# A change to a kernel

A Trainium2 kernel in Tile for eight cores. Each change is traced through the code before it is run; then its result is given, and at the end why.

## The inputs

From the reference program:

~~~python
kernel_name = 'mk_vit_tower_d1_tok_img1024_r4_73d1cf'
~~~

The reference program's inputs, by name, type and shape, before any split over the cores:

~~~text
x: bfloat16 [16, 3, 256, 256]
L0_tok_scharr: bfloat16 [2, 1, 3, 3]
L0_attn_w_qkv: bfloat16 [3072, 256]
L0_attn_w_out: bfloat16 [256, 1024]
L0_ffn_sim_matrix: bfloat16 [256, 16]
L0_ffn_gates: bfloat16 [16]
L0_ffn_q_proj: bfloat16 [16, 256, 128]
L0_ffn_k_proj: bfloat16 [16, 256, 128]
L0_ffn_v_proj: bfloat16 [16, 256, 128]
L0_ffn_o_proj: bfloat16 [16, 128, 256]
~~~

## The kernel

This version passes the check below.

~~~python
import math
import ml_dtypes
import numpy as np
import concourse.bass as bass
import concourse.tile as tile
from concourse import mybir
BF = mybir.dt.bfloat16
F32 = mybir.dt.float32
F32R = mybir.dt.float32r
A = mybir.AluOpType
AF = mybir.ActivationFunctionType
AX = mybir.AxisListType.X
PSUM = bass.MemoryType.PSUM
NI = 2
GRAY = (0.2989, 0.587, 0.114)
def input_shard_spec():
    return {"x": (("core_a", "core_b", "hbm"), None, None, None)}
def _tables():
    p = np.arange(128)
    j = p % 32
    inv = 1.0 / 10000.0 ** (2.0 * j / 64.0)
    ang = (np.arange(256, dtype=np.float32)[None, :] * inv[:, None].astype(np.float32)).astype(np.float32)
    cos, sin = np.cos(ang), np.sin(ang)
    rope = np.concatenate([cos, -sin, sin], axis=1).astype(np.float32)
    mask = np.zeros((128, 320), np.float32)
    c1 = np.arange(128)[None, :] - p[:, None]
    c0 = np.arange(192)[None, :] - p[:, None]
    mask[:, 0:128] = (c1 >= 0) & (c1 <= 64)
    mask[:, 128:320] = (c0 >= 0) & (c0 <= 64)
    diag = np.zeros((128, 3, 130), np.float32)
    for dy in range(3):
        diag[p, dy, p + 2 - dy] = 1.0
    return rope, mask, diag.reshape(128, 390)
def kernel(tc, ins, outs):
    nc = tc.nc
    out = outs[0]
    x_d, sch_d = ins["x"], ins["L0_tok_scharr"]
    wqkv_d, wout_d = ins["L0_attn_w_qkv"], ins["L0_attn_w_out"]
    sim_d, gates_d = ins["L0_ffn_sim_matrix"], ins["L0_ffn_gates"]
    rope_np, mask_np, diag_np = _tables()
    bf = ml_dtypes.bfloat16
    rope_t = nc.inline_tensor(rope_np.astype(bf), name="rope_tab")
    mask_t = nc.inline_tensor(mask_np.astype(bf), name="mask_tab")
    diag_t = nc.inline_tensor(np.concatenate([diag_np, np.eye(128)], axis=1).astype(bf), name="diag_tab")
    with (
        tc.tile_pool(name="const", bufs=1) as cp,
        tc.tile_pool(name="work", bufs=2) as wp,
        tc.tile_pool(name="small", bufs=4) as sp,
        tc.tile_pool(name="ps_s", bufs=1, space=PSUM) as pS,
        tc.tile_pool(name="ps_a", bufs=2, space=PSUM) as pA,
        tc.tile_pool(name="ps_b", bufs=2, space=PSUM) as pB,
        tc.tile_pool(name="ps_f", bufs=2, space=PSUM) as pF,
    ):
        ectx = tc.tile_pool(name="early", bufs=1)
        ep = ectx.__enter__()
        xin = [ep.tile([128, 2, 3, 256], BF, name=f"x{i}") for i in range(NI)]
        def loadx(i, r, eng):
            eng.dma_start(out=xin[i][:, r, :, :], in_=x_d[i, :, r * 128:(r + 1) * 128, :].rearrange("c p w -> p c w"))
        sch = cp.tile([128, 18], BF, name="sch")
        diag = cp.tile([128, 518], BF, name="diag")
        warm = cp.tile([128, 512], BF, name="warm")
        nc.gpsimd.memset(warm[:], 0.0)
        wj = cp.tile([128, 1], F32, name="wj")
        nc.scalar.activation(out=wj[:], in_=warm[:, 0:1], func=AF.Exp)
        wps = pF.tile([128, 512], F32, name="mm")
        for _ in range(15):
            nc.tensor.matmul(wps[:], lhsT=warm[:, 0:128], rhs=warm[:], start=True, stop=True)
        nc.sync.dma_start(out=diag[:], in_=diag_t[:, :])
        nc.sync.dma_start(out=sch[:], in_=sch_d[:, :, :, :].rearrange("o i a b -> (o i a b)").partition_broadcast(128))
        loadx(0, 0, nc.sync)
        loadx(0, 1, nc.sync)
        sim = cp.tile([128, 2, 16], BF, name="sim")
        nc.sync.dma_start(out=sim[:], in_=sim_d[:, :].rearrange("(p a) e -> p a e", a=2))
        gts = cp.tile([128, 16], BF, name="gts")
        nc.sync.dma_start(out=gts[:], in_=gates_d[:].partition_broadcast(128))
        idb = diag[:, 390:518]
        wnat = ep.tile([128, 24, 256], BF, name="wnat")
        for q in range(3):
            nc.sync.dma_start(out=wnat[:, q * 8:(q + 1) * 8, :], in_=wqkv_d[q * 1024:(q + 1) * 1024, :].rearrange("(b p) c -> p b c", p=128))
        rope = cp.tile([128, 3, 256], BF, name="rope")
        nc.sync.dma_start(out=rope[:].rearrange("p a b -> p (a b)"), in_=rope_t[:, :])
        mask = cp.tile([128, 320], BF, name="mask")
        nc.sync.dma_start(out=mask[:], in_=mask_t[:, :])
        for r in range(2):
            loadx(1, r, nc.sync)
        wonat = ep.tile([128, 2, 1024], BF, name="wonat")
        nc.sync.dma_start(out=wonat[:], in_=wout_d[:, :].rearrange("(b p) c -> p b c", p=128))
        mw = []
        for nm in ("q", "k", "v"):
            t = cp.tile([128, 16, 2, 128], BF, name=f"mw{nm}")
            nc.sync.dma_start(out=t[:].rearrange("p e a h -> p e (a h)"), in_=ins[f"L0_ffn_{nm}_proj"][:, :, :].rearrange("e (p a) h -> p e (a h)", a=2))
            mw.append(t)
        ow = cp.tile([128, 16, 256], BF, name="ow")
        nc.sync.dma_start(out=ow[:], in_=ins["L0_ffn_o_proj"][:, :, :].rearrange("e h c -> h e c"))
        mh = cp.tile([128, 16], F32, name="mh")
        nc.gpsimd.memset(mh[:], -0.5)
        zbs = []
        for o in range(2):
            zb = ep.tile([128, 3, 384], F32R, name=f"zb{o}")
            nc.gpsimd.memset(zb[:, :, 0:127].bitcast(F32), 0.0)
            nc.gpsimd.memset(zb[:, :, 257:384].bitcast(F32), 0.0)
            zbs.append(zb)
        grays = []
        for i in range(NI):
            g = ep.tile([128, 2, 258], F32R, name=f"gray{i}")
            nc.gpsimd.memset(g[:, :, 0:1].bitcast(F32), 0.0)
            nc.gpsimd.memset(g[:, :, 257:258].bitcast(F32), 0.0)
            grays.append(g)
        pt = []
        for b in range(4):
            t = cp.tile([128, 2, 384], BF, name=f"pt{b}")
            nc.gpsimd.memset(t[:, :, 320:384], 0.0)
            pt.append(t)
        vt = []
        for i in range(NI):
            t = cp.tile([128, 2, 16, 65], BF, name=f"vt{i}")
            nc.gpsimd.memset(t[:, :, :, 64:65], 1.0)
            vt.append(t)
        onesf = cp.tile([128, 128], F32, name="onesf")
        nc.gpsimd.memset(onesf[:], 1.0)
        idf = cp.tile([128, 128], F32, name="idf")
        nc.gpsimd.tensor_copy(idf[:], idb)
        s18 = cp.tile([128, 18], F32, name="s18")
        nc.vector.tensor_scalar(out=s18[:], in0=sch[:], scalar1=0.5, scalar2=None, op0=A.mult)
        def bands(o):
            for dx in range(3):
                k = o * 3 + dx
                sc = [s18[:, o * 9 + dy * 3 + dx:o * 9 + dy * 3 + dx + 1] for dy in range(3)]
                t1 = sp.tile([128, 130], F32, name="bt1")
                nc.scalar.activation(out=t1[:], in_=diag[:, 0:130], func=AF.Copy, scale=sc[0])
                t2 = sp.tile([128, 130], F32, name="bt2")
                nc.vector.scalar_tensor_tensor(out=t2[:], in0=diag[:, 130:260], scalar=sc[1], in1=t1[:], op0=A.mult, op1=A.add)
                nc.vector.scalar_tensor_tensor(out=zbs[o][:, dx, 127:257], in0=diag[:, 260:390], scalar=sc[2], in1=t2[:], op0=A.mult, op1=A.add)
        snr = cp.tile([128, 2, 16], F32R, name="snr")
        sig = cp.tile([128, 16], F32, name="sig")
        def router_consts():
            simq = sp.tile([128, 2, 16], F32, name="simq")
            nc.vector.tensor_tensor(out=simq[:], in0=sim[:], in1=sim[:], op=A.mult)
            cs = pF.tile([128, 16], F32, name="mm")
            for cc in range(2):
                nc.tensor.matmul(cs[:], lhsT=onesf[:], rhs=simq[:, cc, :], start=cc == 0, stop=cc == 1)
            csx = sp.tile([128, 16], F32, name="csx")
            nc.vector.tensor_scalar(out=csx[:], in0=cs[:], scalar1=1e-24, scalar2=None, op0=A.max)
            csr = sp.tile([128, 16], F32, name="csr")
            nc.gpsimd.tensor_tensor(out=csr[:], in0=csx[:], in1=mh[:], op=A.pow)
            nc.vector.tensor_tensor(out=snr[:], in0=sim[:], in1=csr[:].unsqueeze(1).to_broadcast([128, 2, 16]), op=A.mult)
            sg = sp.tile([128, 16], F32, name="sg")
            nc.scalar.activation(out=sg[:], in_=gts[:], func=AF.Exp, scale=-1.0)
            sg1 = sp.tile([128, 16], F32, name="sg1")
            nc.vector.tensor_scalar(out=sg1[:], in0=sg[:], scalar1=1.0, scalar2=None, op0=A.add)
            nc.vector.reciprocal(out=sig[:], in_=sg1[:])
        def gray(i):
            xi, g = xin[i], grays[i]
            g0 = ep.tile([128, 2, 256], F32, name="g0", bufs=2)
            nc.scalar.mul(g0[:], xi[:, :, 0, :], GRAY[0])
            g1 = ep.tile([128, 2, 256], F32, name="g1", bufs=2)
            nc.vector.scalar_tensor_tensor(out=g1[:], in0=xi[:, :, 1, :], scalar=GRAY[1], in1=g0[:], op0=A.mult, op1=A.add)
            nc.vector.scalar_tensor_tensor(out=g[:, :, 1:257], in0=xi[:, :, 2, :], scalar=GRAY[2], in1=g1[:], op0=A.mult, op1=A.add)
        def conv(i, pool):
            g = grays[i]
            ab = ep.tile([128, 2, 2, 256], F32, name="ab", bufs=2)
            for o in range(2):
                e = pool.tile([128, 2, 256], F32, name="mm")
                for dx in range(3):
                    nc.tensor.matmul(e[:, :, :], lhsT=zbs[o][:, dx, 128:256], rhs=g[:, :, dx:dx + 256], start=dx == 0, stop=False)
                for dx in range(3):
                    nc.tensor.matmul(e[:, 0, :], lhsT=zbs[o][:, dx, 0:128], rhs=g[:, 1, dx:dx + 256], start=False, stop=False)
                    nc.tensor.matmul(e[:, 1, :], lhsT=zbs[o][:, dx, 256:384], rhs=g[:, 0, dx:dx + 256], start=False, stop=dx == 2)
                nc.scalar.activation(out=ab[:, o, :, :], in_=e[:, :, :], func=AF.Abs)
            h = cp.tile([128, 2, 256], F32, name=f"h{i}")
            nc.vector.tensor_tensor(out=h[:], in0=ab[:, 0], in1=ab[:, 1], op=A.add)
            return h
        def stats(h, r, mv):
            st = sp.tile([128, 6], F32, name="st")
            nc.vector.bn_stats(out=st[:], in_=h[:, r, :])
            nc.vector.bn_aggr(out=mv[:, r, :], in_=st[:])
        def ln1(i, h, pool):
            mv = sp.tile([128, 2, 2], F32, name="mv")
            for r in range(2):
                stats(h, r, mv)
            vv = sp.tile([128, 2], F32, name="vv")
            nc.vector.tensor_scalar(out=vv[:], in0=mv[:, :, 1], scalar1=1.0 + 1e-6, scalar2=1e-11, op0=A.mult, op1=A.add)
            rs = sp.tile([128, 2], F32, name="rs")
            nc.gpsimd.tensor_tensor(out=rs[:], in0=vv[:], in1=mh[:, 0:2], op=A.pow)
            xn = wp.tile([128, 2, 256], BF, name="xn")
            for r in range(2):
                nc.vector.tensor_scalar(out=xn[:, r, :], in0=h[:, r, :], scalar1=mv[:, r, 0:1], scalar2=rs[:, r:r + 1], op0=A.subtract, op1=A.mult)
            tp = pool.tile([128, 2, 256], BF, name="mm")
            for r in range(2):
                for cc in range(2):
                    nc.tensor.transpose(tp[:, cc, r * 128:(r + 1) * 128], xn[:, r, cc * 128:(cc + 1) * 128], idb)
            xT = cp.tile([128, 2, 256], BF, name=f"xT{i}")
            nc.vector.tensor_copy(xT[:], tp[:])
            return xT
        wT = cp.tile([128, 2, 3072], BF, name="wT")
        woT = cp.tile([128, 8, 256], BF, name="woT")
        def evac(k, dst, src):
            if k % 2 == 0:
                nc.vector.tensor_copy(dst, src)
            else:
                nc.scalar.copy(dst, src)
        def wtrans(q):
            for cc in range(2):
                tp = pF.tile([128, 8, 128], BF, name="mm")
                for b in range(8):
                    nc.tensor.transpose(tp[:, b, :], wnat[:, q * 8 + b, cc * 128:(cc + 1) * 128], idb)
                if q == 2:
                    for u in range(2):
                        evac(cc, wT[:, cc, q * 1024 + u * 512:q * 1024 + (u + 1) * 512], tp[:, u * 4:(u + 1) * 4, :].rearrange("p a b -> p (a b)"))
                else:
                    for hf in range(2):
                        evac(cc, wT[:, cc, q * 1024:(q + 1) * 1024].rearrange("p (g h j d) -> p h g j d", h=2, j=4, g=4)[:, hf],
                             tp[:].rearrange("p (g b) (j h d) -> p h g (b j) d", j=2, h=2, g=4)[:, hf])
        def wotrans():
            for u in range(2):
                tp = pF.tile([128, 4, 256], BF, name="mm")
                for b in range(4):
                    for cc in range(2):
                        nc.tensor.transpose(tp[:, b, cc * 128:(cc + 1) * 128], wonat[:, cc, (u * 4 + b) * 128:(u * 4 + b + 1) * 128], idb)
                for v in range(2):
                    evac(u, woT[:, u * 4 + v * 2:u * 4 + v * 2 + 2, :], tp[:, v * 2:v * 2 + 2, :])
        def vproj(i, xT, pool):
            V = vt[i]
            for kb in range(2):
                for u in range(2):
                    vp = pool.tile([128, 512], F32, name="mm")
                    for cc in range(2):
                        nc.tensor.matmul(vp[:], lhsT=xT[:, cc, kb * 128:(kb + 1) * 128], rhs=wT[:, cc, 2048 + u * 512:2048 + (u + 1) * 512], start=cc == 0, stop=cc == 1)
                    nc.scalar.copy(V[:, kb, u * 8:(u + 1) * 8, 0:64], vp[:].rearrange("p (a b) -> p a b", a=8))
        hs, xTs = [None] * NI, [None] * NI
        bands(0)
        gray(0)
        bands(1)
        hs[0] = conv(0, pA)
        router_consts()
        wtrans(0)
        wtrans(1)
        xTs[0] = ln1(0, hs[0], pB)
        wtrans(2)
        npt = [0]
        def proj_qk(i, g):
            xT = xTs[i]
            raw = wp.tile([128, 2, 2, 256], BF, name="raw")
            for w in range(2):
                qp = pA.tile([128, 2, 256], F32, name="mm")
                for hf in range(2):
                    for cc in range(2):
                        lh = wT[:, cc, w * 1024 + g * 256 + hf * 128:w * 1024 + g * 256 + hf * 128 + 128]
                        nc.tensor.matmul(qp[:, hf, :], lhsT=lh, rhs=xT[:, cc, :], start=cc == 0, stop=cc == 1)
                nc.scalar.copy(raw[:, w], qp[:])
            t1 = wp.tile([128, 2, 2, 256], BF, name="rt1")
            nc.vector.tensor_tensor(out=t1[:].rearrange("p w h t -> p (w h) t"), in0=raw[:].rearrange("p w h t -> p (w h) t"), in1=rope[:, 0:1, :].to_broadcast([128, 4, 256]), op=A.mult)
            t2 = wp.tile([128, 2, 2, 256], BF, name="rt2")
            nc.vector.tensor_tensor(out=t2[:], in0=raw[:, :, ::-1, :], in1=rope[:, 1:3, :].unsqueeze(1).to_broadcast([128, 2, 2, 256]), op=A.mult)
            qk = wp.tile([128, 2, 2, 256], BF, name="qk")
            nc.vector.tensor_tensor(out=qk[:], in0=t1[:], in1=t2[:], op=A.add)
            return qk
        def att(i, g, qk):
            V, aT = vt[i], aTs[i]
            aos = []
            for u in range(2):
                S = pS.tile([128, 2, 512], F32, name="S")
                for blk in range(2):
                    for hf in range(2):
                        for jj in range(2):
                            j = 2 * u + jj
                            pr = slice(32 * j, 32 * j + 32)
                            if blk == 0:
                                nc.tensor.matmul(S[:, jj, 128:320], lhsT=qk[pr, 1, hf, 0:128], rhs=qk[pr, 0, hf, 0:192], start=hf == 0, stop=hf == 1)
                            else:
                                nc.tensor.matmul(S[:, jj, 0:128], lhsT=qk[pr, 1, hf, 128:256], rhs=qk[pr, 0, hf, 128:256], start=hf == 0, stop=hf == 1)
                P = pt[npt[0] % 4]
                npt[0] += 1
                nc.scalar.activation(out=P[:, :, 0:320], in_=S[:, :, 0:320], func=AF.Exp, scale=0.125)
                nc.vector.tensor_tensor(out=P[:, :, 0:320], in0=P[:, :, 0:320], in1=mask[:].unsqueeze(1).to_broadcast([128, 2, 320]), op=A.mult)
                pv = pB.tile([128, 2, 2, 65], F32, name="mm")
                for jj in range(2):
                    hd = g * 4 + u * 2 + jj
                    nc.tensor.matmul(pv[:, 0, jj, :], lhsT=P[:, jj, 128:256], rhs=V[:, 0, hd, :], start=True, stop=True)
                    nc.tensor.matmul(pv[:, 1, jj, :], lhsT=P[:, jj, 256:384], rhs=V[:, 0, hd, :], start=True, stop=False)
                    nc.tensor.matmul(pv[:, 1, jj, :], lhsT=P[:, jj, 0:128], rhs=V[:, 1, hd, :], start=False, stop=True)
                rd = sp.tile([128, 2, 2], F32, name="rd")
                nc.vector.reciprocal(out=rd[:], in_=pv[:, :, :, 64])
                ao = wp.tile([128, 2, 2, 64], BF, name="ao", bufs=4)
                nc.vector.tensor_tensor(out=ao[:], in0=pv[:, :, :, 0:64], in1=rd[:].unsqueeze(3).to_broadcast([128, 2, 2, 64]), op=A.mult)
                aos.append(ao)
            tp = pB.tile([128, 2, 256], BF, name="mm")
            for u in range(2):
                for qb in range(2):
                    nc.tensor.transpose(tp[:, u, qb * 128:(qb + 1) * 128], aos[u][:, qb].rearrange("p a b -> p (a b)"), idb)
            nc.scalar.copy(aT[:, g * 2:g * 2 + 2, :], tp[:])
        def oproj(i, aT, pool):
            h1 = cp.tile([128, 2, 256], F32, name=f"h1{i}")
            for qb in range(2):
                op_ = pool.tile([128, 256], F32, name="mm")
                for b in range(8):
                    nc.tensor.matmul(op_[:], lhsT=aT[:, b, qb * 128:(qb + 1) * 128], rhs=woT[:, b, :], start=b == 0, stop=b == 7)
                nc.vector.tensor_tensor(out=h1[:, qb, :], in0=op_[:], in1=hs[i][:, qb, :], op=A.add)
            return h1
        aTs = [wp.tile([128, 8, 256], BF, name="aT") for _ in range(NI)]
        qk = {}
        qk[0, 0] = proj_qk(0, 0)
        vproj(0, xTs[0], pB)
        qk[0, 1] = proj_qk(0, 1)
        att(0, 0, qk[0, 0])
        qk[0, 2] = proj_qk(0, 2)
        att(0, 1, qk[0, 1])
        gray(1)
        hs[1] = conv(1, pF)
        qk[0, 3] = proj_qk(0, 3)
        att(0, 2, qk[0, 2])
        wotrans()
        xTs[1] = ln1(1, hs[1], pF)
        ectx.__exit__(None, None, None)
        lctx = tc.tile_pool(name="late", bufs=2, reuse_waits="tile")
        lp_ = lctx.__enter__()
        fin = cp.tile([128, NI * 2, 256], BF, name="fin")
        def router(i, h1, T):
            mv = sp.tile([128, 2, 2], F32, name="mv")
            for r in range(2):
                stats(h1, r, mv)
            ve = sp.tile([128, 2], F32, name="ve")
            nc.vector.tensor_scalar(out=ve[:], in0=mv[:, :, 1], scalar1=1e-5, scalar2=None, op0=A.add)
            r2 = sp.tile([128, 2], F32, name="r2")
            nc.gpsimd.tensor_tensor(out=r2[:], in0=ve[:], in1=mh[:, 0:2], op=A.pow)
            xl = wp.tile([128, 2, 256], F32, name="xl")
            for r in range(2):
                nc.vector.tensor_scalar(out=xl[:, r, :], in0=h1[:, r, :], scalar1=mv[:, r, 0:1], scalar2=r2[:, r:r + 1], op0=A.subtract, op1=A.mult)
            n2 = sp.tile([128, 2], F32, name="n2")
            nc.vector.tensor_tensor(out=n2[:], in0=r2[:], in1=r2[:], op=A.mult)
            n3 = sp.tile([128, 2], F32, name="n3")
            nc.vector.scalar_tensor_tensor(out=n3[:], in0=mv[:, :, 1], scalar=256.0, in1=n2[:], op0=A.mult, op1=A.mult)
            n4 = sp.tile([128, 2], F32, name="n4")
            nc.vector.tensor_scalar(out=n4[:], in0=n3[:], scalar1=1e-24, scalar2=None, op0=A.max)
            iv = sp.tile([128, 2], F32, name="iv")
            nc.gpsimd.tensor_tensor(out=iv[:], in0=n4[:], in1=mh[:, 0:2], op=A.pow)
            tp = T("t").tile([128, 2, 256], F32, name="mm")
            for r in range(2):
                for cc in range(2):
                    nc.tensor.transpose(tp[:, cc, r * 128:(r + 1) * 128], xl[:, r, :].rearrange("p (c a) -> p c a", a=2)[:, :, cc], idf[:])
            xr = wp.tile([128, 2, 256], F32R, name="xr")
            nc.vector.tensor_copy(xr[:], tp[:])
            xb = wp.tile([128, 2, 256], BF, name="xb")
            nc.scalar.copy(xb[:], tp[:])
            lp = T("t").tile([128, 2, 16], F32, name="mm")
            for r in range(2):
                for cc in range(2):
                    nc.tensor.matmul(lp[:, r, :], lhsT=xr[:, cc, r * 128:(r + 1) * 128], rhs=snr[:, cc, :], start=cc == 0, stop=cc == 1)
            lg = sp.tile([128, 2, 16], F32, name="lg")
            t8 = sp.tile([128, 2, 8], F32, name="t8")
            for r in range(2):
                nc.vector.scalar_tensor_tensor(out=lg[:, r, :], in0=lp[:, r, :], scalar=iv[:, r:r + 1], in1=sig[:], op0=A.mult, op1=A.subtract)
                nc.vector.max(out=t8[:, r, :], in_=lg[:, r, :])
            gm = sp.tile([128, 2], F32, name="gm")
            nc.vector.tensor_scalar(out=gm[:], in0=t8[:, :, 0], scalar1=0.0, scalar2=None, op0=A.max)
            ina = sp.tile([128, 2], F32, name="ina")
            nc.vector.tensor_scalar(out=ina[:], in0=t8[:, :, 0], scalar1=0.0, scalar2=None, op0=A.is_le)
            df = sp.tile([128, 2, 16], F32, name="df")
            for r in range(2):
                nc.vector.tensor_scalar(out=df[:, r, :], in0=lg[:, r, :], scalar1=0.0, scalar2=gm[:, r:r + 1], op0=A.max, op1=A.subtract)
            ex = sp.tile([128, 2, 16], F32, name="ex")
            nc.scalar.activation(out=ex[:], in_=df[:], func=AF.Exp)
            fb = sp.tile([128, 2, 16], F32, name="fb")
            for r in range(2):
                nc.vector.tensor_scalar(out=fb[:, r, :], in0=lg[:, r, :], scalar1=t8[:, r, 1:2], scalar2=ina[:, r:r + 1], op0=A.is_ge, op1=A.mult)
            mk = sp.tile([128, 2, 16], F32, name="mk")
            nc.vector.scalar_tensor_tensor(out=mk[:], in0=lg[:], scalar=0.0, in1=fb[:], op0=A.is_gt, op1=A.max)
            em = sp.tile([128, 2, 16], F32, name="em")
            nc.vector.tensor_tensor(out=em[:], in0=ex[:], in1=mk[:], op=A.mult)
            se = sp.tile([128, 2], F32, name="se")
            nc.vector.tensor_reduce(out=se[:], in_=em[:], axis=AX, op=A.add)
            ri = sp.tile([128, 2], F32, name="ri")
            nc.vector.reciprocal(out=ri[:], in_=se[:])
            wb = sp.tile([128, 2, 16], BF, name="wb")
            nc.vector.tensor_tensor(out=wb[:], in0=em[:], in1=ri[:].unsqueeze(2).to_broadcast([128, 2, 16]), op=A.mult)
            return xb, wb
        def moe(i, h1, xb, wb, T, send):
            WB = lp_.tile([128, 16, 256], BF, name="WB")
            zs = [lp_.tile([128, 8, 2, 256], BF, name="zz", bufs=4) for _ in range(2)]
            accs = {}
            def proj(w, e):
                if w not in accs:
                    accs[w] = T(f"acc{w}").tile([128, 256], F32, name="mm")
                for cc in range(2):
                    nc.tensor.matmul(accs[w][:], lhsT=mw[w][:, e, cc, :], rhs=zs[e // 8][:, e % 8, cc, :], start=e == 0 and cc == 0, stop=e == 15 and cc == 1)
            qkT = [None] * 3
            def pevac(w):
                qkT[w] = wp.tile([128, 256], F32R if w < 2 else BF, name=f"qk{w}")
                nc.scalar.copy(qkT[w][:], accs[w][:])
            both = T("two")
            for e2 in range(8):
                bp = T("bp").tile([128, 2, 256], F32, name="mm")
                for ee in range(2):
                    for r in range(2):
                        e = e2 * 2 + ee
                        nc.tensor.matmul(bp[:, ee, r * 128:(r + 1) * 128], lhsT=wb[:, r, e:e + 1].to_broadcast([128, 128]), rhs=idb, start=True, stop=True)
                nc.scalar.copy(WB[:, e2 * 2:e2 * 2 + 2, :], bp[:])
                for ee in range(2):
                    e = e2 * 2 + ee
                    nc.vector.tensor_tensor(out=zs[e // 8][:, e % 8], in0=xb[:], in1=WB[:, e:e + 1, :].to_broadcast([128, 2, 256]), op=A.mult)
                    if both:
                        proj(0, e)
                        proj(1, e)
            yield
            for w in range(3):
                if w == 2 or not both:
                    for e in range(16):
                        proj(w, e)
                pevac(w)
            yield
            sc = 1.0 / math.sqrt(128.0)
            Ss, Ps, rss, PTs, oTs = [], [], [], [], []
            for r in range(2):
                S = T("t").tile([128, 256], F32, name="mm")
                nc.tensor.matmul(S[:], lhsT=qkT[0][:, r * 128:(r + 1) * 128], rhs=qkT[1][:], start=True, stop=True)
                Ss.append(S)
            for r in range(2):
                mx = sp.tile([128, 1], F32, name="mx")
                nc.vector.tensor_reduce(out=mx[:], in_=Ss[r][:], axis=AX, op=A.max)
                nb = sp.tile([128, 1], F32, name="nb")
                nc.vector.tensor_scalar(out=nb[:], in0=mx[:], scalar1=-sc, scalar2=None, op0=A.mult)
                P = wp.tile([128, 256], BF, name="P")
                su = sp.tile([128, 1], F32, name="su")
                nc.scalar.activation(out=P[:], in_=Ss[r][:], func=AF.Exp, scale=sc, bias=nb[:], accum_out=su[:])
                rs = sp.tile([128, 1], F32, name="rsu")
                nc.vector.reciprocal(out=rs[:], in_=su[:])
                Ps.append(P)
                rss.append(rs)
            tv = T("t").tile([128, 2, 128], BF, name="mm")
            for kb in range(2):
                nc.tensor.transpose(tv[:, kb, :], qkT[2][:, kb * 128:(kb + 1) * 128], idb)
            vv = wp.tile([128, 2, 128], BF, name="vv2")
            nc.vector.tensor_copy(vv[:], tv[:])
            for r in range(2):
                tp2 = T("t").tile([128, 2, 128], BF, name="mm")
                for kb in range(2):
                    nc.tensor.transpose(tp2[:, kb, :], Ps[r][:, kb * 128:(kb + 1) * 128], idb)
                PT = wp.tile([128, 2, 128], BF, name="PT")
                nc.vector.tensor_copy(PT[:], tp2[:])
                op2 = T("t").tile([128, 128], F32, name="mm")
                for kb in range(2):
                    nc.tensor.matmul(op2[:], lhsT=vv[:, kb, :], rhs=PT[:, kb, :], start=kb == 0, stop=kb == 1)
                oT = wp.tile([128, 128], BF, name="oT")
                nc.vector.tensor_copy(oT[:], op2[:])
                oTs.append(oT)
            yield
            oe = lp_.tile([128, 16, 256], BF, name="oe", tag="zz", bufs=4)
            for r in range(2):
                rc = slice(r * 128, (r + 1) * 128)
                for u in range(4):
                    nc.vector.tensor_tensor(out=oe[:, u * 4:u * 4 + 4, rc], in0=WB[:, u * 4:u * 4 + 4, rc], in1=oTs[r][:].unsqueeze(1).to_broadcast([128, 4, 128]), op=A.mult)
                f = T("f").tile([128, 256], F32, name="mm")
                for e in range(16):
                    nc.tensor.matmul(f[:], lhsT=oe[:, e, rc], rhs=ow[:, e, :], start=e == 0, stop=e == 15)
                nc.vector.scalar_tensor_tensor(out=fin[:, i * 2 + r, :], in0=f[:], scalar=rss[r][:], in1=h1[:, r, :], op0=A.mult, op1=A.add)
                send(i, r)
        class Banks:
            def __init__(self, table):
                self.table, self.n = table, {}
            def __call__(self, key):
                seq = self.table.get(key, self.table["t"])
                if not isinstance(seq, list):
                    return seq
                self.n[key] = self.n.get(key, -1) + 1
                return seq[self.n[key] % len(seq)]
        T0 = Banks({"t": [pF], "two": False})
        T1 = Banks({"t": [pA, pB], "acc0": [pA], "acc1": [pA], "acc2": [pB], "bp": [pB], "two": True})
        every = [cp.tile([128, 8, 2 * 256], BF, name="ev0"), cp.tile([128, 8, 256], BF, name="ev1"), cp.tile([128, 8, 256], BF, name="ev2")]
        ov = out[:, :, :].rearrange("(s i) (t p) c -> i p s t c", i=NI, p=128)
        with tc.collective(replica_groups=[list(range(8))], shared_outs=[e[:] for e in every], sems=3) as cc_:
            def send(i, r):
                if i == 0 and r == 0:
                    return
                k = 0 if i == 0 else 1 + r
                src = fin[:, 0:2, :].rearrange("p a c -> p (a c)") if i == 0 else fin[:, 2 + r, :]
                n = cc_.remote_dma_broadcast_einops(every[k][:], src, remote_sem=cc_.sems[k], repeat="R p f -> S p R f")
                cc_.wait_inc(cc_.sems[k], n, acquire=[every[k][:]])
                if i == 0:
                    for t in range(2):
                        nc.sync.dma_start(out=ov[0][:, :, t, :], in_=every[0][:, :, t * 256:(t + 1) * 256])
                else:
                    nc.sync.dma_start(out=ov[1][:, :, r, :], in_=every[k][:])
            att(0, 3, qk[0, 3])
            h10 = oproj(0, aTs[0], pB)
            xb0, wb0 = router(0, h10, T0)
            qk[1, 0] = proj_qk(1, 0)
            vproj(1, xTs[1], pB)
            qk[1, 1] = proj_qk(1, 1)
            att(1, 0, qk[1, 0])
            m0 = moe(0, h10, xb0, wb0, T0, send)
            next(m0)
            qk[1, 2] = proj_qk(1, 2)
            att(1, 1, qk[1, 1])
            qk[1, 3] = proj_qk(1, 3)
            att(1, 2, qk[1, 2])
            att(1, 3, qk[1, 3])
            h11 = oproj(1, aTs[1], pB)
            xb1, wb1 = router(1, h11, T1)
            m1 = moe(1, h11, xb1, wb1, T1, send)
            next(m1)
            next(m0)
            next(m0)
            next(m1)
            next(m1)
            list(m0)
            list(m1)
        lctx.__exit__(None, None, None)
~~~

## The check

Each version is built for the chip and then run in the instruction-level simulator with its race detector on. The run must end, and the outputs must be finite and agree with the reference within bounds. A version can fail by a data race, a semaphore race, a deadlock, NaN or inf, wrong values, a read of memory that it has not written, or a refusal by the build. The simulator fills memory that was never written with NaN and refuses most reads of bytes that still belong to an earlier tile. Tile gives a tile its slot at its first write; tiles of one tag take their slots in the order in which the code first writes them, while other ready work may be reordered; a deadlock over slots is found when the kernel is built. The race detector takes semaphore waits and drains, with what follows from them, as order. Queue order serves between TensorE's matmuls and transposes, except in the row-tile case below; on another engine it does not order a compute instruction's write after an earlier compute instruction's read, whatever the distance. It also counts as data races, when nothing orders them, two engines on one PSUM bank and 32-partition quadrant, reads included; two matmuls from different row tiles of one tiling mode into one bank and quadrant; and two Pool instructions in which different Q7 cores both read or both write the same 16 partitions, the cores being counted from each operand's start partition. A wait on an engine's compute instruction covers its earlier compute instructions. Most reads of SBUF or PSUM bytes last written under another tensor's name are refused, padding included.

## Change 1, to the kernel above

~~~diff
--- before.py
+++ after.py
@@ -126,9 +126,9 @@
             for dx in range(3):
                 k = o * 3 + dx
                 sc = [s18[:, o * 9 + dy * 3 + dx:o * 9 + dy * 3 + dx + 1] for dy in range(3)]
-                t1 = sp.tile([128, 130], F32, name="bt1")
+                t1 = ep.tile([128, 130], F32, name="bt1", bufs=3)
                 nc.scalar.activation(out=t1[:], in_=diag[:, 0:130], func=AF.Copy, scale=sc[0])
-                t2 = sp.tile([128, 130], F32, name="bt2")
+                t2 = ep.tile([128, 130], F32, name="bt2", bufs=3)
                 nc.vector.scalar_tensor_tensor(out=t2[:], in0=diag[:, 130:260], scalar=sc[1], in1=t1[:], op0=A.mult, op1=A.add)
                 nc.vector.scalar_tensor_tensor(out=zbs[o][:, dx, 127:257], in0=diag[:, 260:390], scalar=sc[2], in1=t2[:], op0=A.mult, op1=A.add)
         snr = cp.tile([128, 2, 16], F32R, name="snr")
@@ -252,7 +252,7 @@
             nc.vector.tensor_tensor(out=t1[:].rearrange("p w h t -> p (w h) t"), in0=raw[:].rearrange("p w h t -> p (w h) t"), in1=rope[:, 0:1, :].to_broadcast([128, 4, 256]), op=A.mult)
             t2 = wp.tile([128, 2, 2, 256], BF, name="rt2")
             nc.vector.tensor_tensor(out=t2[:], in0=raw[:, :, ::-1, :], in1=rope[:, 1:3, :].unsqueeze(1).to_broadcast([128, 2, 2, 256]), op=A.mult)
-            qk = wp.tile([128, 2, 2, 256], BF, name="qk")
+            qk = wp.tile([128, 2, 2, 256], BF, name="qk", bufs=3)
             nc.vector.tensor_tensor(out=qk[:], in0=t1[:], in1=t2[:], op=A.add)
             return qk
         def att(i, g, qk):
@@ -302,15 +302,18 @@
         qk[0, 0] = proj_qk(0, 0)
         vproj(0, xTs[0], pB)
         qk[0, 1] = proj_qk(0, 1)
+        gray(1)
+        hs[1] = conv(1, pF)
         att(0, 0, qk[0, 0])
+        xTs[1] = ln1(1, hs[1], pF)
         qk[0, 2] = proj_qk(0, 2)
         att(0, 1, qk[0, 1])
-        gray(1)
-        hs[1] = conv(1, pF)
         qk[0, 3] = proj_qk(0, 3)
         att(0, 2, qk[0, 2])
+        qk[1, 0] = proj_qk(1, 0)
+        att(0, 3, qk[0, 3])
+        vproj(1, xTs[1], pF)
         wotrans()
-        xTs[1] = ln1(1, hs[1], pF)
         ectx.__exit__(None, None, None)
         lctx = tc.tile_pool(name="late", bufs=2, reuse_waits="tile")
         lp_ = lctx.__enter__()
@@ -480,25 +483,21 @@
                         nc.sync.dma_start(out=ov[0][:, :, t, :], in_=every[0][:, :, t * 256:(t + 1) * 256])
                 else:
                     nc.sync.dma_start(out=ov[1][:, :, r, :], in_=every[k][:])
-            att(0, 3, qk[0, 3])
+            qk[1, 1] = proj_qk(1, 1)
             h10 = oproj(0, aTs[0], pB)
+            att(1, 0, qk[1, 0])
             xb0, wb0 = router(0, h10, T0)
-            qk[1, 0] = proj_qk(1, 0)
-            vproj(1, xTs[1], pB)
-            qk[1, 1] = proj_qk(1, 1)
-            att(1, 0, qk[1, 0])
-            m0 = moe(0, h10, xb0, wb0, T0, send)
-            next(m0)
             qk[1, 2] = proj_qk(1, 2)
             att(1, 1, qk[1, 1])
             qk[1, 3] = proj_qk(1, 3)
             att(1, 2, qk[1, 2])
             att(1, 3, qk[1, 3])
             h11 = oproj(1, aTs[1], pB)
+            m0 = moe(0, h10, xb0, wb0, T0, send)
             xb1, wb1 = router(1, h11, T1)
             m1 = moe(1, h11, xb1, wb1, T1, send)
+            next(m0)
             next(m1)
-            next(m0)
             next(m0)
             next(m1)
             next(m1)
~~~

### Trace

1. The diff, hunk by hunk.
 - `bands`: `bt1` and `bt2` move from pool `small` (4 slots) to `early` (3 slots each). The shape stays [128, 130] F32.
 - `proj_qk`: tag `qk` in `work` goes from 2 slots to 3.
 - Main sequence: `gray(1)` and `conv(1, pF)` move before `att(0, 0)`, and `ln1(1)` moves after it. `proj_qk(1, 0)`, `att(0, 3)` and `vproj(1, xTs[1], pF)` move before `wotrans` and the exit of `early`. `vproj(1)` uses pF instead of pB.
 - Collective block: `qk[1, 1]` and `att(1, 0)` are moved. `m0 = moe(...)` and its first `next(m0)` move after `oproj(1)`. One of the later `next(m0)` lines disappears.

2. Space. Growth in the early phase: `qk` adds 2048 bytes per partition. `bt1`/`bt2` padded to 544 leave `small` as 8 × 544 = 4352 and enter `early` as 6 × 544 = 3264. The net is +960.
 - `const`: about 98112 (projection weights 24576, `ow` 8192, `wT` 12288, `ev*` 16384, `vt` 8320, `pt` 6144 and the rest).
 - `work`: 49664, with `qk` at 6144.
 - `small`: 1888 × 4 = 7552.
 - `early`: x 6144, `wnat` 12288, `wonat` 4096, `zb` 9216, gray 4160, `g0`/`g1` 8192, `ab` 8192, `bt` 3264 = 55552.
 - The sum is 210880 against about 208 KiB, so about 2 KiB remains. The late pool holds 16384 + 32768 = 49152, less than `early`. PSUM is unchanged: `S` takes 2 banks, pA, pB and pF 2 each, 8 in all.

3. Do three `bt1` slots suffice? Six tiles are written, `dx` 0..2 for `o` 0 and 1. Each is read by the next VectorE line only, so trip 3 reuses slot 0 after that read. All accesses lie before `ectx.__exit__`. Closed.

4. Does the `qk` rotation hold? The order is (0,0) slot 0, (0,1) slot 1, (0,2) slot 2, (0,3) slot 0 after `att(0, 0)`, (1,0) slot 1 after `att(0, 1)`, (1,1) slot 2 after `att(0, 2)`, (1,2) slot 0 after `att(0, 3)`, (1,3) slot 1 after `att(1, 0)`. Every reader that must finish stands earlier in the code than the write that waits. Closed.

5. Are the moved reads written first? `proj_qk(1, 0)` reads `xTs[1]`, set by `ln1(1, hs[1], pF)` after `att(0, 0)`. `vproj(1)` reads the same tile and `wT`, filled by `wtrans(2)`. `wotrans` precedes `oproj(0)` and still reads `wonat` before the exit of `early`. `aT` has two slots, first written by `att(0, 0)` and `att(1, 0)` in that order. pF tiles from conv, `ln1`, `vproj` and `wotrans` are each evacuated directly after being written. No missing writer appears.

6. The generator steps. `moe` has three yields: after the WB/zz stage (a), after projection and `pevac` (b), after attention up to `oTs` (c). The tail (d) writes `oe`.
 - Before: m0a, m1a, m0b, m0c, m1b, m1c, m0d, m1d.
 - After: `next(m0)`, `next(m1)`, `next(m0)`, `next(m1)`, `next(m1)`, then `list(m0)`, `list(m1)`. That is m0a, m1a, m0b, m1b, m1c, then m0c and m0d, then m1d.
 So image 1's attention stage is now written before image 0's, while image 0's tail still comes before image 1's.

7. Tags across that order.
 - `qk0`..`qk2`, 2 slots: m0b takes one, m1b the other. No wait.
 - `rsu`, 4 slots: two from m1c, two from m0c. No wait.
 - `P` and `PT`, 2 slots: m1c fills both, and its own transposes or `op2` matmuls read them, so m0c can follow.
 - PSUM: m0 uses pF throughout. m1 holds `acc0` and `acc1` on pA from m1a until `pevac` in m1b, while `bp` uses pB and `acc2` uses pB. Each is released by work that is not behind m0c.

8. Tag `oT`: `oT = wp.tile([128, 128], BF, name="oT")` in `work`, so 2 slots. m1c writes image 1's `oT` for r = 0 and r = 1 and fills both. Their only reader is in m1d: `in1=oTs[r][:].unsqueeze(1).to_broadcast(...)`, the line that writes `oe`. m0c then writes image 0's `oT` for r = 0, which needs a slot, and so waits for that m1d line. Can m1d run ahead of m0c to free it, since ready work may be reordered?

9. Test through `oe`: it has `tag="zz", bufs=4`. The writes under `zz` in code order are m0's two `zs`, m1's two `zs`, m0's `oe` as fifth, m1's `oe` as sixth. Tiles of one tag are first written in code order, so m1's `oe` cannot be first written before m0's `oe`. The first write of m0's `oe` reads `oTs[0]` of image 0, which has no slot. The cycle is:
 - m0 `oT` (r = 0) waits for a slot, released by m1d's reads of image 1's `oT`;
 - those reads are the writes of m1's `oe`, which come after the first write of m0's `oe`;
 - m0's `oe` needs m0's `oT` (r = 0).
 Nothing outside this loop releases any of the three.

10. Check against the old order, where `oT` also had four tiles over two slots. There m0c took the two slots and m1c waited for m0d. m0d writes the fifth `zz` tile, ahead of the sixth, and needs only image 0's `oT`, already present. That work could be brought forward, so the wait ended. The order of (c) and the order of (d) agreed; now they are opposite, which is what closes the loop.

11. Remaining place: `send`. The skip of `i == 0 and r == 0` is unchanged, and image 0's tail still sends first, on `sems[0]`, with image 1 on `sems[1]` and `sems[2]`. Semaphore indices are unaltered.

12. Weighing: space fits narrowly, and the `qk`, `bt` and pF changes hold. The slot cycle between `oT` and `zz` does not depend on timing, because each edge is fixed by slot count, by what an instruction reads or by code order of first writes. It would be met when the kernel is built, before any data is computed. The forecast is a deadlock over slots.

Verdict before the run: it deadlocks (chance of passing: 4 in 100).

### Result

The version deadlocked.

~~~text
concourse.bass_interp.DeadlockException: Deadlock detected!
Tile oT_1634 (needed by I-1635, InstTensorCopy from kernel.py::447) is waiting for a slot of tag 'oT' (without tag= or offset=, a tile's tag is its name) of pool 'work' (bufs=2); all of that tag's slots are held by oT_1587, oT_1597.
If the tiles on a line above must be live at the same time, raise bufs= for their tag or give some of them another tag.
Core 0, ins I-1645, InstTensorCopy from kernel.py::447 deadlocked waiting for instruction I-1635, InstTensorCopy from kernel.py::447 to start in instruction I-1645
Core 0, ins I-1647, InstTensorTensor from kernel.py::454 deadlocked waiting for instruction I-1635, InstTensorCopy from kernel.py::447 to complete in instruction I-1647
Core 0, ins I-1648, InstTensorTensor from kernel.py::454 deadlocked waiting for instruction I-1635, InstTensorCopy from kernel.py::447 to complete in instruction I-1648
Core 0, ins I-1652, InstMatmult from kernel.py::457 deadlocked waiting for instruction I-1647, InstTensorTensor from kernel.py::454 to complete in instruction I-1652
Core 0, ins I-1653, InstMatmult from kernel.py::457 deadlocked waiting for instruction I-1647, InstTensorTensor from kernel.py::454 to complete in instruction I-1653
Core 0, ins I-1653, InstMatmult from kernel.py::457 deadlocked waiting for instruction I-1652, InstMatmult from kernel.py::457 to start in instruction I-1653
Core 0, ins I-1654, InstMatmult from kernel.py::457 de
~~~

## Trying a fix

Steps 8 and 9 found this fault: `oT_1634` is image 0's r = 0 tile, while `oT_1587` and `oT_1597` are image 1's. A repair must let all four live together; `bufs=4` does so and keeps the new stage order, unlike another `next(m0)`.

~~~diff
--- before.py
+++ after.py
@@ -444,5 +444,5 @@
                 for kb in range(2):
                     nc.tensor.matmul(op2[:], lhsT=vv[:, kb, :], rhs=PT[:, kb, :], start=kb == 0, stop=kb == 1)
-                oT = wp.tile([128, 128], BF, name="oT")
+                oT = wp.tile([128, 128], BF, name="oT", bufs=4)
                 nc.vector.tensor_copy(oT[:], op2[:])
                 oTs.append(oT)
~~~

Four slots hold every `oT` tile of the kernel, so image 0's copies wait for no read in image 1's tail. The `oe` tiles then follow in `zz` order, on slots freed by image 0's projections. `rsu` already has four slots, and `P` and `PT` are freed within their stage. The cost is 512 bytes per partition: 210880 becomes 211392 of about 208 KiB. A fault hidden behind the build-time deadlock remains the main risk. Chance of passing: 90 in 100.

The patched version passed the check.

The run confirms that four `oT` slots cure the deadlock and that no second fault lay behind it in this check; the patched version was not run on a chip. The whole change stays, at 512 bytes more per partition. "A repair must let all four live together" is too strong: the first kernel passed with four `oT` tiles over two slots, because its attention stages and tails ran in one image order.

## Why change 1 failed

The deciding rule is that tiles of one tag are first written in code order, as the check's description states. It fixes image 0's `oe` ahead of image 1's, so ready work cannot be reordered past that point to release image 1's `oT` tiles.

In the first kernel image 0's attention stage came first, in the same order as the tails. Image 1's `oT` waited only for a tail that could already run.

On a chip. The build stops while the instructions are being ordered, so no program exists and nothing reaches a chip.

The trace in hindsight. The forecast was right, and by the real cause. Steps 8 and 9 decided it, and both hold. The recount agrees: `const` 98112, `work` 49664, `small` 7552 and `early` 55552 sum to 210880, leaving about 1,900 bytes of about 208 KiB; the net growth is 960; the stage orders in step 6 match the code. The patched version adds 512 bytes and keeps the `qk`, `bt` and pF changes together with the new stage order, which settles those doubts for this check. The message confirms the `oT` half of the cycle by name; the `zz` half rests on the stated slot rule.

To carry over. When the resume order of interleaved generators changes, list each shared tag's first writes and last reads in the new order. Two tags whose orders oppose each other, such as `oT` filled by image 1 first and `zz` written by image 0 first, can close a slot cycle.
